# Two transformer layers: split-precision attention, gated feed-forward, rotary attention, routed experts

A Trainium2 kernel in raw Bass, and a series of changes to it. Each change is traced through the code, then its result is given.

The kernel runs as a series of phases, each with at most one program per engine, and semaphores order the engines. `project_phase` normalises the tokens, multiplies them by the projection weights, splits each query and key result into three bfloat16 parts on the scalar, vector and Pool engines, and stores the parts to DRAM from the sync engine. The sync engine then copies groups of four heads from DRAM into rotating sets of stacks, counted by `s_ld`; the tensor engine forms scores from a stack, the scalar engine takes exponentials, and the tensor engine sums them against the values in PSUM. `s_av` counts finished sums and tells the sync and Pool engines when a set may be refilled. Merge, feed-forward, routing and expert phases follow on the tokens kept in `X`.

## The inputs

The reference program's inputs, by name, type and shape:

~~~text
L0_attn_z: float32 [4, 1024, 128]
L0_attn_W_qkv: float32 [384, 128]
L0_ffn_w_gate: float32 [352, 128]
L0_ffn_w_up: float32 [352, 128]
L0_ffn_w_down: float32 [128, 352]
L1_attn_w_qkv: float32 [384, 128]
L1_attn_w_out: float32 [128, 128]
L1_attn_b_out: float32 [128]
L1_ffn_router_w: float32 [128, 8]
L1_ffn_w1: float32 [8, 128, 512]
L1_ffn_w2: float32 [8, 512, 128]
L1_ffn_bias: float32 [1, 1, 128]
~~~

## The kernel

This version passes the check below. Parts that the changes do not touch are left out, as marked.

~~~python
from contextlib import ExitStack
import numpy as np
import concourse.bass as bass
from concourse import mybir
F32 = mybir.dt.float32
BF16 = mybir.dt.bfloat16
I32 = mybir.dt.int32
U32 = mybir.dt.uint32
ALU = mybir.AluOpType
ACT = mybir.ActivationFunctionType
AX = mybir.AxisListType
B, N, D = 4, 1024, 128
H, DH = 16, 8
P = 128
TOK = B * N
T = TOK // P
TB = N // P
CH = 512
NCH = TOK // CH
TC = CH // P
HG = 4
G = B * H // HG
VH = DH + 1
VW = 32
PARTS = 3
KR = PARTS * PARTS * DH
SCALE = float(DH) ** -0.5
I = 352
FC = [(0, 128), (128, 128), (256, 96)]
QB = 16
E = 8
F = 512
FE = F // P
CAP = TOK // E
SLOTS = 2 * E * CAP
EPS = 1e-5
EXP_BITS = 0x7F800000
HALF_MAGIC = 1.5 * 2.0 ** 22
NUDGE = 1.0 - 2.0 ** -24
MASKED = -1.0e30
# ... lines 41 to 51 left out
class Program:
    def __init__(self, nc, ctx):
        self.nc, self.ctx = nc, ctx
        self.X = ctx.enter_context(nc.sbuf_tensor("X", [P, T, D], F32))
        self.ident = ctx.enter_context(nc.sbuf_tensor("ident", [P, P], F32))
        self.identb = ctx.enter_context(nc.sbuf_tensor("identb", [P, P], BF16))
        self.maskb = ctx.enter_context(nc.sbuf_tensor("maskb", [P, P], BF16))
        self.qs = nc.dram_tensor("q_parts", [PARTS, B * D, N], BF16, kind="Internal").ap()
        self.ks = nc.dram_tensor("k_parts", [PARTS, B * D, N], BF16, kind="Internal").ap()
        self.qr = nc.dram_tensor("q_rot_parts", [PARTS, B * D, N], BF16, kind="Internal").ap()
        self.kr = nc.dram_tensor("k_rot_parts", [PARTS, B * D, N], BF16, kind="Internal").ap()
        self.taken = nc.dram_tensor("tokens_taken", [SLOTS, D], F32, kind="Internal").ap()
        self.made = nc.dram_tensor("tokens_made", [SLOTS, D], F32, kind="Internal").ap()
def load_phase(p, x):
    nc = p.nc
    with ExitStack() as c:
        s_x = c.enter_context(nc.semaphore("x_loaded"))
        s_c = c.enter_context(nc.semaphore("constants_made"))
        block = c.enter_context(nc.Block())
        @block.sync
        def _(sp):
            xv = x.rearrange("b (t p) d -> p (b t) d", p=P)
            for b in range(B):
                sp.dma_start(p.X[:, b * TB:(b + 1) * TB, :], xv[:, b * TB:(b + 1) * TB, :]).then_inc(s_x, 16)
            sp.wait_ge(s_x, 16 * B)
        @block.gpsimd
        def _(pool):
            ch = Chain(pool, s_c)
            ch.inc(pool.memset(p.ident[:, :], 0.0))
            ch.inc(pool.memset(p.identb[:, :], 0.0))
            ch.link(pool.memset(p.maskb[:, :], MASKED))
            for m in (p.ident, p.identb):
                ch.inc(pool.affine_select(out=m[:, :], in_=m[:, :], compare_op=ALU.not_equal, fill=1.0,
                                          base=0, pattern=[[-1, P]], channel_multiplier=1))
            ch.inc(pool.affine_select(out=p.maskb[:, :], in_=p.maskb[:, :], compare_op=ALU.is_gt, fill=0.0,
                                      base=0, pattern=[[-1, P]], channel_multiplier=1))
# ... lines 88 to 103 left out
NORM_AT = 2 * T + 1
NORM_OUT = NORM_AT + 2
def norm_sqrt(act, sem, at, rstd, s_std):
    act.wait_ge(sem, at)
    act.activation(rstd[:, :], rstd[:, :], ACT.Sqrt).then_inc(s_std, 1)
def project_phase(p, w_qkv, rotary, stacks):
    nc = p.nc
    tag = "p0_" if rotary is None else "p1_"
    kinds = 4 if rotary is not None else 2
    RING = 3
    STORES = 6
    with ExitStack() as c:
        def sb(name, shape, dt=F32):
            return c.enter_context(nc.sbuf_tensor(tag + name, shape, dt))
        def sem(name):
            return c.enter_context(nc.semaphore(name))
        stats, mv, rstd = sb("stats", [P, T, 6]), sb("mv", [P, T, 2]), sb("rstd", [P, T])
        xn, xt = sb("xn", [P, T, D]), sb("xt", [P, TOK])
        raw, w = sb("raw", [P, 3, D]), sb("w", [P, 5, D])
        rest = sb("rest", [P, RING, CH])
        part = sb("part", [P, STORES, PARTS, CH], BF16)
        if rotary is not None:
            rot, rot2, tab = sb("rot", [P, RING, CH]), sb("rot2", [P, CH]), sb("tab", [P, 2, N])
        psT = [c.enter_context(nc.psum_tensor(tag + f"psT{i}", [P, CH], F32)) for i in range(2)]
        psQ = [c.enter_context(nc.psum_tensor(tag + f"psQ{i}", [P, 2, CH], F32)) for i in range(RING)]
# ... lines 129 to 132 left out
        s_tab = sem("tables_loaded")
        s_w, s_wt, s_wk = sem("weights_loaded"), sem("weights_turned"), sem("weights_kept")
        s_vk = sem("values_kept")
        s_st = [sem(f"parts_stored{i}") for i in range(STORES)]
        block = c.enter_context(nc.Block())
        dst = [p.qs, p.ks, p.qr, p.kr]
        units = [(ci, k) for ci in range(NCH) for k in range(kinds)]
        U = len(units)
        KEPT = 1 if rotary is None else 5
# ... lines 142 to 150 left out
        def _(pe):
# ... lines 152 to 154 left out
            ins.then_inc(s_wt, 1)
            def bank(u):
                if u >= 2:
                    pe.wait_ge(s_tk, u - 1)
# ... lines 159 to 167 left out
            for ci in range(NCH):
# ... lines 169 to 172 left out
                for k in range(kinds):
                    u = ci * kinds + k
                    if u >= RING:
                        pe.wait_ge(s_rest, u - RING + 1)
                    ins = pe.matmul(psQ[u % RING][:, 0, :], w[:, k % 2, :], rhs, start=True, stop=True)
                    if k >= 2:
# ... lines 179 to 186 left out
        def _(act):
            act.wait_ge(s_wt, 1)
            if rotary is None:
                act.activation(w[:, 0:3, :].rearrange("p c (h d) -> p c h d", d=DH),
                               psQ[0][:, 0, 0:3 * D].rearrange("p (h c d) -> p c h d", c=3, d=DH),
                               ACT.Copy).then_inc(s_wk, 1)
            else:
                act.activation(w[:, 0:3, :], psQ[0][:, 0, 0:3 * D].rearrange("p (c e) -> p c e", c=3),
                               ACT.Copy).then_inc(s_wk, 1)
                for k in range(2):
                    src = psQ[0][:, 0, k * D:(k + 1) * D].rearrange("p (a two) -> p a two", two=2)
                    to = w[:, 3 + k, :].rearrange("p (a two) -> p a two", two=2)
                    act.activation(to[:, :, 0:1], src[:, :, 1:2], ACT.Copy).then_inc(s_wk, 1)
                    act.activation(to[:, :, 1:2], src[:, :, 0:1], ACT.Copy).then_inc(s_wk, 1)
            norm_sqrt(act, s_d, NORM_AT, rstd, s_std)
            def keep_inputs(ci):
                act.wait_ge(s_t, use["x", ci] + 1)
                act.activation(xt[:, ci * CH:(ci + 1) * CH], psT[use["x", ci] % 2][:, :], ACT.Copy).then_inc(s_tk, 1)
            def keep_values(ci):
                act.wait_ge(s_t, use["v", ci] + 1)
                b, at = ci * CH // N, ci * CH % N // P
                act.activation(stacks.values[:, b * HG:(b + 1) * HG, at:at + TC, :].rearrange("p g t w -> p t g w"),
                               psT[use["v", ci] % 2][:, :].rearrange("p (t g w) -> p t g w", t=TC, g=HG),
                               ACT.Copy).then_inc(s_tk, 1)
                if ci == N // CH - 1:
                    act.wait_ge(s_tk, use["v", ci] + 1)
                    act.sem_inc(s_vk, 1)
            def second_part(u):
                act.wait_ge(s_rest, u + 1)
                act.activation(part[:, u % STORES, 1, :], rest[:, u % RING, :], ACT.Copy).then_inc(s_p1, 1)
            keep_inputs(0)
            for u, (ci, k) in enumerate(units):
                if k == 0 and ci + 1 < NCH:
                    keep_inputs(ci + 1)
                if u >= STORES:
                    act.wait_ge(s_st[u % STORES], 16 * (u // STORES))
                if k < 2:
                    act.wait_ge(s_q, u + 1)
                    src = psQ[u % RING][:, 0, :]
                else:
                    act.wait_ge(s_rot, rotated(u) + 1)
                    src = rot[:, u % RING, :]
                act.activation(part[:, u % STORES, 0, :], src, ACT.Copy).then_inc(s_p0, 1)
                if u >= 1:
                    second_part(u - 1)
                if k == kinds - 1:
# ... lines 233 to 235 left out
        def _(dve):
            ch = Chain(dve, s_d)
            norm_steps(p, dve, ch, stats, mv, rstd, xn, s_std)
            if rotary is not None:
                dve.wait_ge(s_tab, 32)
            def rotate(u, at):
                dve.wait_ge(s_q, u + 1)
                n = rotated(u)
                if n:
                    dve.wait_ge(s_rot, n)
                dve.tensor_tensor(rot[:, u % RING, :], psQ[u % RING][:, 0, :], tab[:, 0, at:at + CH],
                                  ALU.mult).then_inc(s_mul, 1)
                dve.tensor_tensor(rot2[:, :], psQ[u % RING][:, 1, :], tab[:, 1, at:at + CH], ALU.mult).then_inc(s_mul, 1)
                dve.wait_ge(s_mul, 2 * (n + 1))
                dve.tensor_tensor(rot[:, u % RING, :], rot[:, u % RING, :], rot2[:, :], ALU.add).then_inc(s_rot, 1)
            def take_rest(u):
                dve.wait_ge(s_p0, u + 1)
                if u >= RING:
                    dve.wait_ge(s_p2, u - RING + 1)
                src = psQ[u % RING][:, 0, :] if u % kinds < 2 else rot[:, u % RING, :]
                dve.tensor_tensor(rest[:, u % RING, :], src, part[:, u % STORES, 0, :], ALU.subtract).then_inc(s_rest, 1)
            for u, (ci, k) in enumerate(units):
                if k >= 2:
                    rotate(u, ci * CH % N)
# ... lines 260 to 263 left out
        def _(pool):
            if rotary is None:
                stacks.clear(pool)
            for u in range(U):
                pool.wait_ge(s_p1, u + 1)
                pool.tensor_tensor(part[:, u % STORES, 2, :], rest[:, u % RING, :], part[:, u % STORES, 1, :],
                                   ALU.subtract).then_inc(s_p2, 1)
            pool.wait_ge(s_vk, 1)
            pool.wait_ge(stacks.s_clear, stacks.CLEARS)
            for st in range(stacks.sets):
                stacks.fill(pool, st, st)
        @block.sync
        def _(sp):
            sp.dma_start(raw[:, :, :], w_qkv.rearrange("(t p) d -> p t d", p=P)).then_inc(s_w, 16)
            if rotary is not None:
                sp.dma_start(tab[:, 0, :], rotary[0]).then_inc(s_tab, 16)
                sp.dma_start(tab[:, 1, :], rotary[1]).then_inc(s_tab, 16)
            first_group = stacks.copies(0, 0)
            BATCH = (N // CH) * kinds
            AFTER = BATCH + 1
            SHARE = -(-len(first_group) // (U - AFTER))
            for u, (ci, k) in enumerate(units):
                b, at = ci * CH // N, ci * CH % N
                sp.wait_ge(s_p2, u + 1)
                sp.dma_start(dst[k][:, b * D:(b + 1) * D, at:at + CH].rearrange("j p n -> p j n"),
                             part[:, u % STORES, :, :]).then_inc(s_st[u % STORES], 16)
                if u >= AFTER:
                    if u == AFTER:
                        for i in range(STORES):
                            sp.wait_ge(s_st[i], 16 * len(range(i, u + 1, STORES)))
                        sp.wait_ge(stacks.s_clear, stacks.CLEARS)
                    for to, src in first_group[:SHARE]:
                        sp.dma_start(to, src).then_inc(stacks.s_ld[0], 16)
                    del first_group[:SHARE]
            for i in range(STORES):
                sp.wait_ge(s_st[i], 16 * len(range(i, U, STORES)))
class Stacks:
    def __init__(self, p, c, tag, sources, sets, shifted):
        nc = p.nc
        self.p, self.sources, self.sets, self.shifted = p, sources, sets, shifted
        self.stacks = [[c.enter_context(nc.sbuf_tensor(f"{tag}stack{n}_{i}", [P, HG, N], BF16)) for i in range(sets)]
                       for n in range(len(sources))]
        self.values = c.enter_context(nc.sbuf_tensor(f"{tag}values", [P, G, TB, HG * DH], F32))
        self.v = [c.enter_context(nc.sbuf_tensor(f"{tag}v{i}", [P, TB, HG, VH], F32)) for i in range(sets)]
        self.s_ld = [c.enter_context(nc.semaphore(f"stacks_loaded{i}")) for i in range(sets)]
        self.s_clear = c.enter_context(nc.semaphore("stacks_cleared"))
        self.s_v = c.enter_context(nc.semaphore("values_filled"))
        self.CLEARS = sets * (len(sources) + 1)
        self.LOAD = 16 * PARTS * PARTS * len(sources)
    def clear(self, pool):
        for i in range(self.sets):
            for n, stack in enumerate(self.stacks):
                pool.memset(stack[i][:, :, :], 1.0 if self.shifted and n % 2 else 0.0).then_inc(self.s_clear, 1)
            pool.memset(self.v[i][:, :, :, :], 1.0).then_inc(self.s_clear, 1)
    def fill(self, pool, st, g):
        pool.tensor_copy(self.v[st][:, :, :, 0:DH], self.values[:, bass.ds(g, 1), :, :].rearrange(
            "p o t (h d) -> p (o t) h d", d=DH)).then_inc(self.s_v, 1)
    def copies(self, st, g):
        todo = []
        for n, (stack, src) in enumerate(zip(self.stacks, self.sources)):
# ... lines 324 to 329 left out
        return todo
    def load(self, sp, st, g):
        for dst, src in self.copies(st, g):
            sp.dma_start(dst, src).then_inc(self.s_ld[st], 16)
def softmax_phase(p, O, stacks):
    nc = p.nc
    SETS = stacks.sets
    UNITS = 2 * (TB // 2) * HG
    QUADS = UNITS // HG
    LOAD = stacks.LOAD
    (q, k), v, s_ld = stacks.stacks, stacks.v, stacks.s_ld
    MMS = HG * TB * 2
    LEAD = 2 * HG
    with ExitStack() as c:
        def sb(name, shape, dt=F32):
            return c.enter_context(nc.sbuf_tensor(name, shape, dt))
        def sem(name):
            return c.enter_context(nc.semaphore(name))
# ... lines 348 to 352 left out
        psS = [c.enter_context(nc.psum_tensor(f"psS{i}", [P, 2, CH], F32)) for i in range(2)]
        psM = [c.enter_context(nc.psum_tensor(f"psM{i}", [P, CH], F32)) for i in range(3)]
        psO = c.enter_context(nc.psum_tensor("psO", [P, CH], F32))
# ... lines 356 to 363 left out
        READS = MMS + 1
        TURN = MMS % 3
        assert TURN == 1
        @block.tensor
        def _(pe):
            pe.sem_inc(s_av, 2)
            def max_mm(st, m, base):
                pe.wait_ge(s_r, base + (m if m > 2 else min(m + 1, 2)))
                pe.matmul(psM[m % 3][:, :], q[st][:, m // (2 * TB), m // 2 % TB * P:(m // 2 % TB + 1) * P],
                          k[st][:, m // (2 * TB), m % 2 * CH:(m % 2 + 1) * CH],
                          start=True, stop=True).then_inc(s_m, 1)
            assert MMS == 2 * UNITS
            def max_turn(count):
                pe.wait_ge(s_mc, count)
                pe.transpose(psM[TURN][0:HG * TB, 0:P], nm[:, :], p.ident[:, :]).then_inc(s_m, 1)
            def av(st, quad, half):
                cq, jp = quad // (TB // 2), quad % (TB // 2)
                for h in range(HG):
                    ins = pe.matmul(psO[VW * h:VW * h + VH, :], v[st][:, 2 * jp + half, h, :],
                                    pr[quad % 2][:, h, half, :], start=(jp == 0 and half == 0),
                                    stop=(jp == TB // 2 - 1 and half == 1), skip_group_check=True)
                if half == 1:
                    ins.then_inc(s_av, 1)
            def exp_group(gi, st, following, ahead, loaded=None):
                for u in range(UNITS):
                    quad, h = u // HG, u % HG
                    cq, jp = quad // (TB // 2), quad % (TB // 2)
                    if u == 0:
                        pe.wait_ge(s_sh, (gi + 1) * (16 * PARTS))
                    pe.wait_ge(s_e, gi * UNITS + (u + 1))
                    for jj in range(2):
                        j = 2 * jp + jj
# ... lines 396 to 400 left out
                    else:
                        if h == 0 and ahead is not None:
                            pe.wait_ge(s_ld[ahead], loaded)
                        turn = [(ahead, m, (gi + 2) * READS) for m in ((0, 1), (2,), (3,), (4,))[h] if ahead is not None]
                    for x in turn[:1]:
                        max_mm(*x)
                    if u >= HG and h in (1, 2):
# ... lines 408 to 410 left out
                        if h == 1:
                            pe.wait_ge(s_e, gi * UNITS + (quad * HG + 2))
                            if before % (TB // 2) == 0:
                                pe.wait_ge(s_ev, gi * 2 + (before // (TB // 2) + 1))
                        av(st, before, h - 1)
                    for x in turn[1:]:
# ... lines 417 to 419 left out
                if ahead is not None:
                    for m in range(5, LEAD):
                        max_mm(ahead, m, (gi + 2) * READS)
                pe.wait_ge(s_e, gi * UNITS + (UNITS + 2))
                av(st, QUADS - 1, 0)
                av(st, QUADS - 1, 1)
            pe.wait_ge(s_oz, 1)
            pe.wait_ge(s_ld[0], LOAD)
            for m in range(MMS):
                max_mm(0, m, 0)
            max_turn(1)
            pe.wait_ge(s_ld[1], LOAD)
            for m in range(LEAD):
                max_mm(1, m, READS)
            ROUNDS = (G - 1) // SETS - 1
# ... lines 435 to 441 left out
        def _(act):
            act.sem_inc(s_e, 2)
            act.sem_inc(s_ev, 1)
            def keep(gi, cq):
                act.wait_ge(s_av, gi * QUADS + ((cq + 1) * (TB // 2) + 2))
                act.activation(O[:, bass.ds(gi, 1), cq * CH:(cq + 1) * CH], psO[:, :].unsqueeze(1),
                               ACT.Copy).then_inc(s_ev, 1)
            def group(gi, first=False):
                for u in range(UNITS):
                    quad, h = u // HG, u % HG
                    if h == 0:
                        act.wait_ge(s_av, gi * QUADS + (quad + 1))
                    act.wait_ge(s_s, gi * UNITS + (u + 1))
                    act.activation(pr[quad % 2][:, h, :, :], psS[u % 2][:, :, :], ACT.Exp, scale=SCALE).then_inc(s_e, 1)
                    if u == 1 and not first:
                        keep(gi - 1, 1)
                    if u == (TB // 2) * HG + 3:
                        keep(gi, 0)
            group(0, True)
            with act.Fori(0, G - 1) as i:
                group(i + 1)
            keep(G - 1, 1)
        @block.vector
        def _(dve):
            dve.memset(psO[:, :], 0.0).then_inc(s_oz, 1)
            dve.sem_inc(s_r, 2)
            def group(g, first=False):
                if not first:
                    dve.wait_ge(s_mc, g)
                for m in range(MMS):
                    dve.wait_ge(s_m, g * READS + (m + 1))
                    dve.tensor_reduce(mh[:, m // 2, m % 2:m % 2 + 1], psM[m % 3][:, :], AX.X, ALU.max).then_inc(s_r, 1)
                dve.wait_ge(s_r, g * READS + (MMS + 2))
                dve.tensor_reduce(nm[:, :], mh[:, :, :], AX.X, ALU.max, negate=True).then_inc(s_mc, 1)
                dve.wait_ge(s_m, g * READS + READS)
                if not first:
                    dve.wait_ge(s_sh, g * (16 * PARTS))
                tp = psM[TURN][0:HG * TB, 0:P]
                dve.tensor_copy(shp[:, 0, :], tp).then_inc(s_shp, 1)
                dve.wait_ge(s_shp, g * 3 + 1)
                dve.tensor_tensor(ra[:, :], tp, shp[:, 0, :], ALU.subtract).then_inc(s_r, 1)
                dve.wait_ge(s_r, g * READS + (READS + 2))
                dve.tensor_copy(shp[:, 1, :], ra[:, :]).then_inc(s_shp, 1)
                dve.wait_ge(s_shp, g * 3 + 2)
                dve.tensor_tensor(shp[:, 2, :], ra[:, :], shp[:, 1, :], ALU.subtract).then_inc(s_shp, 1)
            group(0, True)
            with dve.Fori(0, G - 1) as i:
                group(i + 1)
        @block.gpsimd
        def _(pool):
            def fill(st, g):
                pool.wait_ge(s_av, g * QUADS + (2 - (SETS - 1) * QUADS))
                stacks.fill(pool, st, g)
            with pool.Fori(1, G // SETS) as i:
                for st in range(SETS):
                    fill(st, i * SETS + st)
            fill(0, G - 1)
        @block.sync
        def _(sp):
            def shift(st, g):
                sp.wait_ge(s_shp, g * 3 + 3)
                for j in range(PARTS):
                    sp.dma_start(q[st][KR + j:KR + j + 1, :, :].rearrange("o h (t n) -> o (h t) n", t=TB),
                                 shp[:, j, :]).then_inc(s_sh, 16)
            def over(g):
                sp.wait_ge(s_av, g * QUADS + (QUADS + 2))
            for st in range(1, SETS):
                stacks.load(sp, st, st)
            shift(0, 0)
            with sp.Fori(0, (G - 1) // SETS - 1) as i:
                for s in range(SETS):
                    shift((s + 1) % SETS, i * SETS + (s + 1))
                    over(i * SETS + s)
                    stacks.load(sp, s, i * SETS + (s + SETS))
            last = G - 1 - SETS
            shift(1, last + 1)
            over(last)
            stacks.load(sp, 0, G - 1)
            shift(2, last + 2)
            shift(0, last + 3)
def causal_phase(p, O, den, stacks):
    nc = p.nc
    pairs = [(cq, jp) for cq in range(2) for jp in range((cq + 1) * (TB // 4))]
    QUADS = len(pairs)
    NDEN = HG * TB
    seq, d = [], 0
    for n in range(QUADS):
# ... lines 529 to 534 left out
    U = len(seq)
    assert U % 3 == 2 and QUADS % 2 == 0
    at = {s: n for n, s in enumerate(seq)}
    summed = {at["num", n + 1, half + 1]: (n, half) for n in range(QUADS - 1) for half in range(2)}
    summed.update({U - 2: (QUADS - 1, 0), U - 1: (QUADS - 1, 1)})
    LOAD, v, s_ld = stacks.LOAD, stacks.v, stacks.s_ld
    with ExitStack() as c:
        def sb(name, shape, dt=F32):
            return c.enter_context(nc.sbuf_tensor(name, shape, dt))
        def sem(name):
            return c.enter_context(nc.semaphore(name))
        pr = [sb(f"cprobs{i}", [P, HG, 2, CH]) for i in range(2)]
        ex = [sb(f"exps{i}", [P, 2, CH]) for i in range(2)]
        psS = [c.enter_context(nc.psum_tensor(f"cpsS{i}", [P, 2, CH], F32)) for i in range(3)]
        psO = [c.enter_context(nc.psum_tensor(f"cpsO{i}", [P, CH], F32)) for i in range(2)]
# ... lines 550 to 553 left out
        block = c.enter_context(nc.Block())
        def first_column(cq, j):
            return max(0, j - TC * cq) * P
        @block.tensor
        def _(pe):
            pe.sem_inc(s_av, 2)
            def av(st, n, half):
                cq, jp = pairs[n]
                j = 2 * jp + half
                a = first_column(cq, j)
                for h in range(HG):
                    ins = pe.matmul(psO[cq][VW * h:VW * h + VH, a:CH], v[st][:, j, h, :],
                                    pr[n % 2][:, h, half, a:CH], start=(j == 0),
                                    stop=(j == TC * (cq + 1) - 1), skip_group_check=True)
                if half == 1:
                    ins.then_inc(s_av, 1)
            def group(st, gi, loaded):
                q, k, qr, kr = (s[st] for s in stacks.stacks)
                pe.wait_ge(s_ld[st], loaded)
                for u, (kind, x, y) in enumerate(seq):
                    pe.wait_ge(s_e, gi * U + (u if u > 2 else min(u + 1, 2)))
                    if kind == "den":
                        for kh in range(2):
                            ins = pe.matmul(psS[u % 3][:, kh, :], q[:, x, y * P:(y + 1) * P],
                                            k[:, x, kh * CH:(kh + 1) * CH], start=True, stop=True)
                    else:
                        cq, jp = pairs[x]
                        a = first_column(cq, 2 * jp)
                        for jj in range(2):
                            j = 2 * jp + jj
                            diagonal = first_column(cq, j) if j >= TC * cq else None
                            ins = pe.matmul(psS[u % 3][:, jj, a:CH], kr[:, y, j * P:(j + 1) * P],
                                            qr[:, y, cq * CH + a:(cq + 1) * CH], start=True,
                                            stop=diagonal is None, skip_group_check=True)
                            if diagonal is not None:
                                ins = pe.matmul(psS[u % 3][:, jj, diagonal:diagonal + P], p.identb[:, :],
                                                p.maskb[:, :], start=False, stop=True, skip_group_check=True)
                    ins.then_inc(s_s, 1)
                    if u in summed:
                        n, half = summed[u]
                        if n == 0 and half == 0:
                            pe.wait_ge(stacks.s_v, gi + 1)
                        if half == 0:
                            pe.wait_ge(s_e, gi * U + (at["num", n, HG - 1] + 3))
                            if pairs[n][1] == 0:
                                pe.wait_ge(s_ev, gi * 2 + (pairs[n][0] + 1))
                        av(st, n, half)
            pe.wait_ge(s_oz, 2)
            with pe.Fori(0, G // 2) as i:
# ... lines 603 to 605 left out
        def _(act):
            act.sem_inc(s_e, 2)
            def group(gi):
                for u, (kind, x, y) in enumerate(seq):
                    if kind == "num" and y == 0:
                        act.wait_ge(s_av, gi * QUADS + (x + 1))
                    if kind == "den":
                        act.wait_ge(s_ds, gi * NDEN + (x * TB + y + 1))
                    act.wait_ge(s_s, gi * U + (u + 1))
                    if kind == "den":
                        act.activation(ex[y % 2][:, :, :], psS[u % 3][:, :, :], ACT.Exp, scale=SCALE).then_inc(s_e, 1)
                    else:
                        a = first_column(pairs[x][0], 2 * pairs[x][1])
                        act.activation(pr[x % 2][:, y, :, a:CH], psS[u % 3][:, :, a:CH], ACT.Exp,
                                       scale=SCALE).then_inc(s_e, 1)
            with act.Fori(0, G) as i:
                group(i)
        @block.vector
        def _(dve):
            for i in range(2):
                dve.memset(psO[i][:, :], 0.0).then_inc(s_oz, 1)
            dve.sem_inc(s_ds, 2)
            dve.sem_inc(s_ev, 2)
            def keep(gi, cq):
                last = max(n for n in range(QUADS) if pairs[n][0] == cq)
                dve.wait_ge(s_av, gi * QUADS + (last + 3))
                dve.tensor_copy(O[:, bass.ds(gi, 1), cq * CH:(cq + 1) * CH],
                                psO[cq][:, :].unsqueeze(1)).then_inc(s_ev, 1)
            def group(gi, first=False):
                for u, (kind, x, y) in enumerate(seq):
                    if kind == "den":
                        dve.wait_ge(s_e, gi * U + (u + 3))
                        dve.tensor_reduce(den[:, bass.ds(gi * NDEN + (y * HG + x), 1)], ex[y % 2][:, :, :],
                                          AX.XY, ALU.add).then_inc(s_ds, 1)
                    if (kind, x, y) == ("num", 1, 0) and not first:
                        keep(gi - 1, 1)
                    if (kind, x, y) == ("num", 3, 0):
                        keep(gi, 0)
# ... lines 644 to 648 left out
        def _(pool):
            with pool.Fori(1, G // 2) as i:
                for st in range(2):
                    pool.wait_ge(s_av, i * (2 * QUADS) + (2 + (st - 1) * QUADS))
                    stacks.fill(pool, st, i * 2 + st)
        @block.sync
        def _(sp):
            stacks.load(sp, 1, 1)
            with sp.Fori(0, G // 2 - 1) as i:
                for s in range(2):
                    sp.wait_ge(s_av, i * (2 * QUADS) + ((s + 1) * QUADS + 2))
                    stacks.load(sp, s, i * 2 + (s + 2))
def turned_sums(pe, p, O, t, bank):
    for hg in range(HG):
        ins = pe.transpose(bank[:, hg * P:(hg + 1) * P], O[:, t // TB * HG + hg, t % TB * P:(t % TB + 1) * P],
                           p.ident[:, :])
    return ins
def merge0_phase(p, O):
    nc = p.nc
    RING = 4
    with ExitStack() as c:
        rd = c.enter_context(nc.sbuf_tensor("m0_rden", [P, RING, H], F32))
        y = c.enter_context(nc.sbuf_tensor("m0_y", [P, RING, H, DH], F32))
        ps = [c.enter_context(nc.psum_tensor(f"m0_ps{i}", [P, CH], F32)) for i in range(RING)]
        s_t = c.enter_context(nc.semaphore("sums_turned"))
        s_d = c.enter_context(nc.semaphore("dve_steps"))
        s_y = c.enter_context(nc.semaphore("sums_divided"))
        block = c.enter_context(nc.Block())
        @block.tensor
        def _(pe):
            for t in range(T):
                if t >= RING:
                    pe.wait_ge(s_y, t - RING + 1)
                turned_sums(pe, p, O, t, ps[t % RING]).then_inc(s_t, 1)
        @block.vector
        def _(dve):
            ch = Chain(dve, s_d)
            for t0 in range(0, T, 2):
                for t in (t0, t0 + 1):
                    dve.wait_ge(s_t, t + 1)
                    v = ps[t % RING][:, :].rearrange("p (h w) -> p h w", w=VW)
                    n = ch.inc(dve.reciprocal(rd[:, t % RING, :], v[:, :, DH]))
                dve.wait_ge(s_d, n)
                for t in (t0, t0 + 1):
                    v = ps[t % RING][:, :].rearrange("p (h w) -> p h w", w=VW)
                    dve.tensor_tensor(y[:, t % RING, :, :], v[:, :, 0:DH], bc(rd[:, t % RING, :], DH),
                                      ALU.mult).then_inc(s_y, 1)
                dve.wait_ge(s_y, t0 + 2)
                for t in (t0, t0 + 1):
                    ch.inc(dve.tensor_tensor(p.X[:, t, :], p.X[:, t, :],
                                             y[:, t % RING, :, :].rearrange("p h d -> p (h d)"), ALU.add))
# ... lines 700 to 712 left out
def ffn_phase(p, w_gate, w_up, w_down, stacks):
    nc = p.nc
    XC = 8
    HC = TC
    NH = T // HC
    RING = 3
    LEAD = 3
    with ExitStack() as c:
        def sb(name, shape, dt=F32):
            return c.enter_context(nc.sbuf_tensor(name, shape, dt))
        def sem(name):
            return c.enter_context(nc.semaphore(name))
# ... lines 725 to 736 left out
        psT = [c.enter_context(nc.psum_tensor(f"f_psT{i}", [P, CH], F32)) for i in range(2)]
        psG = [c.enter_context(nc.psum_tensor(f"f_psG{i}", [P, CH], F32)) for i in range(2)]
        psU = [c.enter_context(nc.psum_tensor(f"f_psU{i}", [P, CH], F32)) for i in range(2)]
        psD = [c.enter_context(nc.psum_tensor(f"f_psD{i}", [P, CH], F32)) for i in range(2)]
# ... lines 741 to 765 left out
        def _(sp):
            sp.dma_start(rawd[:, :], w_down).then_inc(s_w, 16)
            for k, w in enumerate((w_gate, w_up)):
                sp.dma_start(raw[:, 3 * k:3 * k + 2, :], w[0:2 * P, :].rearrange("(t q) d -> q t d", q=P)).then_inc(s_w, 16)
            sp.wait_ge(s_z, 2)
            for k, w in enumerate((w_gate, w_up)):
                sp.dma_start(raw[0:FC[2][1], 3 * k + 2, :], w[2 * P:I, :]).then_inc(s_w, 16)
# ... lines 773 to 913 left out
def merge1_phase(p, O, den, w_out, b_out):
    nc = p.nc
    RING = 2
    with ExitStack() as c:
        rd = c.enter_context(nc.sbuf_tensor("m1_rden", [P, G * HG * TB], F32))
        y = c.enter_context(nc.sbuf_tensor("m1_y", [P, T, D], F32))
        yt = c.enter_context(nc.sbuf_tensor("m1_yt", [P, RING, CH], F32))
        bias = c.enter_context(nc.sbuf_tensor("m1_bias", [P, D], F32))
        raw, wo = [c.enter_context(nc.sbuf_tensor(n, [P, D], F32)) for n in ("m1_raw", "m1_wo")]
        psO = [c.enter_context(nc.psum_tensor(f"m1_psO{i}", [P, CH], F32)) for i in range(RING)]
        psY = [c.enter_context(nc.psum_tensor(f"m1_psY{i}", [P, CH], F32)) for i in range(RING)]
        psX = [c.enter_context(nc.psum_tensor(f"m1_psX{i}", [P, CH], F32)) for i in range(RING)]
        s_b = c.enter_context(nc.semaphore("bias_loaded"))
        s_w = c.enter_context(nc.semaphore("weights_loaded"))
        s_wt = c.enter_context(nc.semaphore("weights_turned"))
        s_wk = c.enter_context(nc.semaphore("weights_kept"))
        s_t = c.enter_context(nc.semaphore("sums_turned"))
        s_d = c.enter_context(nc.semaphore("dve_start"))
        s_y = c.enter_context(nc.semaphore("sums_divided"))
        s_yt = c.enter_context(nc.semaphore("quotients_turned"))
        s_yk = c.enter_context(nc.semaphore("quotients_kept"))
        s_o = c.enter_context(nc.semaphore("out_made"))
        s_x = c.enter_context(nc.semaphore("x_added"))
        block = c.enter_context(nc.Block())
        @block.sync
        def _(sp):
            sp.dma_start(bias[:, :], b_out.unsqueeze(0).broadcast_to([P, D])).then_inc(s_b, 16)
            sp.dma_start(raw[:, :], w_out).then_inc(s_w, 16)
        @block.vector
        def _(dve):
            dve.reciprocal(rd[:, :], den[:, :]).then_inc(s_d, 1)
            dve.wait_ge(s_b, 16)
            dve.tensor_tensor(p.X[:, :, :], p.X[:, :, :], bias[:, :].unsqueeze(1).broadcast_to([P, T, D]),
                              ALU.add).then_inc(s_d, 1)
            dve.wait_ge(s_d, 2)
            rv = rd[:, :].rearrange("p (b a t h) -> p b t a h", b=B, a=HG, t=TB)
            def add_out(ci):
                dve.wait_ge(s_o, ci + 1)
                xs = p.X[:, ci * TC:(ci + 1) * TC, :].rearrange("p t d -> p (t d)")
                dve.tensor_tensor(xs, xs, psX[ci % RING][:, :], ALU.add).then_inc(s_x, 1)
            for t in range(T):
                dve.wait_ge(s_t, t + 1)
                r = rv[:, t // TB, t % TB, :, :].unsqueeze(3).broadcast_to([P, HG, HG, DH])
                dve.tensor_tensor(y[:, t, :].rearrange("p (a h d) -> p a h d", a=HG, d=DH),
                                  psO[t % RING][:, :].rearrange("p (a h w) -> p a h w", a=HG, w=VW)[:, :, :, 0:DH], r,
                                  ALU.mult).then_inc(s_y, 1)
                if t % TC == TC - 1 and t >= 2 * TC:
                    add_out(t // TC - 2)
            add_out(NCH - 2)
            add_out(NCH - 1)
        @block.scalar
        def _(act):
            act.wait_ge(s_wt, 1)
            act.activation(wo[:, :], psX[1][:, 0:D], ACT.Copy).then_inc(s_wk, 1)
            for ci in range(NCH):
                act.wait_ge(s_yt, ci + 1)
                if ci >= RING:
                    act.wait_ge(s_o, ci - RING + 1)
                act.activation(yt[:, ci % RING, :], psY[ci % RING][:, :], ACT.Copy).then_inc(s_yk, 1)
# ... lines 973 to 999 left out
def route_phase(p, xn, slots, weights, router):
    nc = p.nc
    TE = T * E
    with ExitStack() as c:
        def sb(name, shape, dt=F32):
            return c.enter_context(nc.sbuf_tensor(name, shape, dt))
        def sem(name):
            return c.enter_context(nc.semaphore(name))
# ... lines 1008 to 1023 left out
        psT = [c.enter_context(nc.psum_tensor(f"r_psT{i}", [P, CH], F32)) for i in range(2)]
        psL = c.enter_context(nc.psum_tensor("r_psL", [P, CH], F32))
        psP = c.enter_context(nc.psum_tensor("r_psP", [P, CH], F32))
# ... lines 1027 to 1031 left out
        def _(sp):
            sp.dma_start(rw[:, :], router).then_inc(s_w, 16)
        @block.gpsimd
        def _(pool):
            ch = Chain(pool, s_c)
            ch.inc(pool.memset(ones[:, :], 1.0))
            ch.inc(pool.memset(tri[:, :], 1.0))
            ch.link(pool.iota(ids_i[:, :], pattern=[[1, E]], base=0, channel_multiplier=0))
            ch.inc(pool.tensor_copy(ids[:, :], ids_i[:, :]))
            ch.inc(pool.affine_select(out=tri[:, :], in_=tri[:, :], compare_op=ALU.is_gt, fill=0.0,
                                      base=0, pattern=[[1, P]], channel_multiplier=-1))
# ... lines 1043 to 1067 left out
        def _(act):
            norm_sqrt(act, s_d, NORM_AT, rstd, s_std)
            for ci in range(NCH):
                act.wait_ge(s_tr, ci + 1)
                act.activation(xt[:, ci * CH:(ci + 1) * CH], psT[ci % 2][:, :], ACT.Copy).then_inc(s_xt, 1)
            act.wait_ge(s_d, 3 * T + 2 + 2)
            act.activation(ex[:, :, :], ex[:, :, :], ACT.Exp).then_inc(s_ex, 1)
# ... lines 1075 to 1112 left out
def expert_phase(p, xn, slots, weights, w1, w2, bias, out):
    nc = p.nc
    NS = 2 * E
    with ExitStack() as c:
        def sb(name, shape, dt=F32):
            return c.enter_context(nc.sbuf_tensor(name, shape, dt))
        def sem(name):
            return c.enter_context(nc.semaphore(name))
# ... lines 1121 to 1128 left out
        psT = [c.enter_context(nc.psum_tensor(f"e_psT{i}", [P, CH], F32)) for i in range(2)]
        psH = [c.enter_context(nc.psum_tensor(f"e_psH{i}", [P, 2, CH], F32)) for i in range(2)]
        psY = [c.enter_context(nc.psum_tensor(f"e_psY{i}", [P, CH], F32)) for i in range(2)]
# ... lines 1132 to 1144 left out
        def _(pool):
            for k in range(2):
                for t in range(T):
                    pool.indirect_dma_start(p.taken[:, :], bass.IndirectOffsetOnAxis(ap=slots[:, k, t:t + 1], axis=0),
                                            xn[:, t, :], None, bounds_check=SLOTS - 1,
                                            oob_is_err=False).then_inc(s_sc[k], 16)
            pool.memset(back[:, :, :, :], 0.0).then_inc(s_cl, 1)
            pool.wait_ge(s_cl, 1)
            for k in range(2):
                for i in range(2):
                    pool.wait_ge(s_st[i], 16 * (E // 2) * (k + 1))
                for t in range(T):
                    pool.indirect_dma_start(back[:, k, t, :], None, p.made[0:(k + 1) * E * CAP, :],
                                            bass.IndirectOffsetOnAxis(ap=slots[:, k, t:t + 1], axis=0),
                                            bounds_check=(k + 1) * E * CAP - 1, oob_is_err=False
                                            ).then_inc(s_bk[2 * k + t // (T // 2)], 16)
# ... lines 1161 to 1261 left out
        def _(act):
            act.sem_inc(s_g, 2)
            def gelu(st, s, first=False):
                if not first:
                    act.wait_ge(s_y, s - 1)
                for f2 in range(2):
                    act.wait_ge(s_h, s * 2 + (f2 + 1))
                    act.activation(ht[st][:, 2 * f2:2 * f2 + 2, :], psH[f2][:, :, :],
                                   ACT.Gelu_apprx_tanh).then_inc(s_g, 1)
            gelu(0, 0, True)
            gelu(1, 1, True)
            with act.Fori(1, NS // 2) as i:
                for st in range(2):
                    gelu(st, i * 2 + st)
# ... lines 1276 to 1312 left out
def build(nc, ins, outs):
    (z, w_qkv0, w_gate, w_up, w_down, w_qkv1, w_out, b_out, router, w1, w2, bias, cos, sin) = ins
    with ExitStack() as ctx:
        p = Program(nc, ctx)
        load_phase(p, z)
        with ExitStack() as c0:
            stacks = Stacks(p, c0, "plain_", (p.qs, p.ks), 3, True)
            project_phase(p, w_qkv0, None, stacks)
            with ExitStack() as c:
                O = c.enter_context(nc.sbuf_tensor("sums0", [P, G, N], F32))
                softmax_phase(p, O, stacks)
                merge0_phase(p, O)
        with ExitStack() as c0:
# ... lines 1326 to 1328 left out
            with ExitStack() as c:
                O = c.enter_context(nc.sbuf_tensor("sums1", [P, G, N], F32))
                den = c.enter_context(nc.sbuf_tensor("den", [P, G * HG * TB], F32))
                causal_phase(p, O, den, stacks)
                merge1_phase(p, O, den, w_out, b_out)
        with ExitStack() as c:
            xn = c.enter_context(nc.sbuf_tensor("tokens_normed", [P, T, D], F32))
            slots = c.enter_context(nc.sbuf_tensor("slots", [P, 2, T], U32))
            weights = c.enter_context(nc.sbuf_tensor("weights", [P, 2, T], F32))
            route_phase(p, xn, slots, weights, router)
            expert_phase(p, xn, slots, weights, w1, w2, bias, outs[0])
def rotary_tables():
# ... lines 1341 to 1346 left out
    return (np.ascontiguousarray(np.tile(cos, (1, H)).T), np.ascontiguousarray(np.tile(sin, (1, H)).T))
_INS = ['L0_attn_z', 'L0_attn_W_qkv', 'L0_ffn_w_gate', 'L0_ffn_w_up', 'L0_ffn_w_down', 'L1_attn_w_qkv',
        'L1_attn_w_out', 'L1_attn_b_out', 'L1_ffn_router_w', 'L1_ffn_w1', 'L1_ffn_w2', 'L1_ffn_bias']
def kernel(**inputs):
# ... lines 1351 to 1356 left out
    ins = [nc.dram_tensor(n, a.shape, mybir.dt.from_np(a.dtype), kind="ExternalInput").ap() for n, a in arrays.items()]
    out = nc.dram_tensor("out_x", (B, N, D), F32, kind="ExternalOutput").ap()
# ... lines 1359 to 1362 left out
~~~

## The check

Each version is built for the chip and then run in the instruction-level simulator with its race detector on. The run must end, and the outputs must be finite and agree with the reference within bounds. A version can fail by a data race (a PSUM bank conflict among them), a semaphore race, a deadlock, NaN or inf, wrong values, a read of memory that it has not written, or a refusal by the build. The simulator fills memory that was never written with NaN and refuses most reads of bytes that still belong to an earlier tile.

## Change 1, to the kernel above

~~~diff
--- before.py
+++ after.py
@@ -121,7 +121,7 @@
         xn, xt = sb("xn", [P, T, D]), sb("xt", [P, TOK])
         raw, w = sb("raw", [P, 3, D]), sb("w", [P, 5, D])
         rest = sb("rest", [P, RING, CH])
-        part = sb("part", [P, STORES, PARTS, CH], BF16)
+        part = sb("part", [P, RING, PARTS, CH], BF16)
         if rotary is not None:
             rot, rot2, tab = sb("rot", [P, RING, CH]), sb("rot2", [P, CH]), sb("tab", [P, 2, N])
         psT = [c.enter_context(nc.psum_tensor(tag + f"psT{i}", [P, CH], F32)) for i in range(2)]
@@ -133,7 +133,7 @@
         s_tab = sem("tables_loaded")
         s_w, s_wt, s_wk = sem("weights_loaded"), sem("weights_turned"), sem("weights_kept")
         s_vk = sem("values_kept")
-        s_st = [sem(f"parts_stored{i}") for i in range(STORES)]
+        s_st = [sem(f"parts_stored{i}") for i in range(RING)]
         block = c.enter_context(nc.Block())
         dst = [p.qs, p.ks, p.qr, p.kr]
         units = [(ci, k) for ci in range(NCH) for k in range(kinds)]
@@ -213,20 +213,20 @@
                     act.sem_inc(s_vk, 1)
             def second_part(u):
                 act.wait_ge(s_rest, u + 1)
-                act.activation(part[:, u % STORES, 1, :], rest[:, u % RING, :], ACT.Copy).then_inc(s_p1, 1)
+                act.activation(part[:, u % RING, 1, :], rest[:, u % RING, :], ACT.Copy).then_inc(s_p1, 1)
             keep_inputs(0)
             for u, (ci, k) in enumerate(units):
                 if k == 0 and ci + 1 < NCH:
                     keep_inputs(ci + 1)
-                if u >= STORES:
-                    act.wait_ge(s_st[u % STORES], 16 * (u // STORES))
+                if u >= RING:
+                    act.wait_ge(s_st[u % RING], 16 * (u // RING))
                 if k < 2:
                     act.wait_ge(s_q, u + 1)
                     src = psQ[u % RING][:, 0, :]
                 else:
                     act.wait_ge(s_rot, rotated(u) + 1)
                     src = rot[:, u % RING, :]
-                act.activation(part[:, u % STORES, 0, :], src, ACT.Copy).then_inc(s_p0, 1)
+                act.activation(part[:, u % RING, 0, :], src, ACT.Copy).then_inc(s_p0, 1)
                 if u >= 1:
                     second_part(u - 1)
                 if k == kinds - 1:
@@ -253,7 +253,7 @@
                 if u >= RING:
                     dve.wait_ge(s_p2, u - RING + 1)
                 src = psQ[u % RING][:, 0, :] if u % kinds < 2 else rot[:, u % RING, :]
-                dve.tensor_tensor(rest[:, u % RING, :], src, part[:, u % STORES, 0, :], ALU.subtract).then_inc(s_rest, 1)
+                dve.tensor_tensor(rest[:, u % RING, :], src, part[:, u % RING, 0, :], ALU.subtract).then_inc(s_rest, 1)
             for u, (ci, k) in enumerate(units):
                 if k >= 2:
                     rotate(u, ci * CH % N)
@@ -266,7 +266,7 @@
                 stacks.clear(pool)
             for u in range(U):
                 pool.wait_ge(s_p1, u + 1)
-                pool.tensor_tensor(part[:, u % STORES, 2, :], rest[:, u % RING, :], part[:, u % STORES, 1, :],
+                pool.tensor_tensor(part[:, u % RING, 2, :], rest[:, u % RING, :], part[:, u % RING, 1, :],
                                    ALU.subtract).then_inc(s_p2, 1)
             pool.wait_ge(s_vk, 1)
             pool.wait_ge(stacks.s_clear, stacks.CLEARS)
@@ -286,17 +286,19 @@
                 b, at = ci * CH // N, ci * CH % N
                 sp.wait_ge(s_p2, u + 1)
                 sp.dma_start(dst[k][:, b * D:(b + 1) * D, at:at + CH].rearrange("j p n -> p j n"),
-                             part[:, u % STORES, :, :]).then_inc(s_st[u % STORES], 16)
+                             part[:, u % RING, :, :]).then_inc(s_st[u % RING], 16)
                 if u >= AFTER:
                     if u == AFTER:
-                        for i in range(STORES):
-                            sp.wait_ge(s_st[i], 16 * len(range(i, u + 1, STORES)))
+                        for i in range(RING):
+                            sp.wait_ge(s_st[i], 16 * len(range(i, u + 1, RING)))
                         sp.wait_ge(stacks.s_clear, stacks.CLEARS)
                     for to, src in first_group[:SHARE]:
                         sp.dma_start(to, src).then_inc(stacks.s_ld[0], 16)
                     del first_group[:SHARE]
-            for i in range(STORES):
-                sp.wait_ge(s_st[i], 16 * len(range(i, U, STORES)))
+            for st in range(1, stacks.sets):
+                stacks.load(sp, st, st)
+            for i in range(RING):
+                sp.wait_ge(s_st[i], 16 * len(range(i, U, RING)))
 class Stacks:
     def __init__(self, p, c, tag, sources, sets, shifted):
         nc = p.nc
@@ -505,8 +507,6 @@
                                  shp[:, j, :]).then_inc(s_sh, 16)
             def over(g):
                 sp.wait_ge(s_av, g * QUADS + (QUADS + 2))
-            for st in range(1, SETS):
-                stacks.load(sp, st, st)
             shift(0, 0)
             with sp.Fori(0, (G - 1) // SETS - 1) as i:
                 for s in range(SETS):
@@ -653,7 +653,6 @@
                     stacks.fill(pool, st, i * 2 + st)
         @block.sync
         def _(sp):
-            stacks.load(sp, 1, 1)
             with sp.Fori(0, G // 2 - 1) as i:
                 for s in range(2):
                     sp.wait_ge(s_av, i * (2 * QUADS) + ((s + 1) * QUADS + 2))
~~~

The change cuts `part` and the `s_st` semaphores from `STORES` to `RING` slots and moves the first loads of the later stack sets from the attention phases into `project_phase`. Two things are to be checked: whether the `s_st` waits keep each `part` slot unwritten until its store has landed, and whether the moved loads start only after their source rows are stored and their stacks cleared.

Before writing part 0 of unit `u`, the scalar engine runs `act.wait_ge(s_st[u % RING], 16 * (u // RING))`. The slot has had `u // RING` earlier users, and each store adds 16. The store of `u - 3` is issued once `s_p2` reaches `u - 2`, behind that unit's own slot wait, so one store per semaphore is in flight and the full count means it has landed. Part 1 comes later in the scalar program, and part 2 follows `s_p1`, so the wait guards all three parts. It can be met, because `second_part(u - 3)` runs in iteration `u - 2`.

The moved `stacks.load(sp, st, st)` stands after the unit loop. Groups 1 and 2 lie in batch 0, since `b * HG:(b + 1) * HG` gives each batch four groups. Units 0 to 3 (plain) or 0 to 7 (rotary) store that batch. The waits at `u == AFTER` cover units through 5 or 9 and all `CLEARS` memsets, and the loads follow them. Both attention phases drop these loads, so each set receives its first group once.

Verdict: it passes the check.

Result: the version passed the check.

## Change 2, on top of change 1

~~~diff
--- before.py
+++ after.py
@@ -111,7 +111,6 @@
     tag = "p0_" if rotary is None else "p1_"
     kinds = 4 if rotary is not None else 2
     RING = 3
-    STORES = 6
     with ExitStack() as c:
         def sb(name, shape, dt=F32):
             return c.enter_context(nc.sbuf_tensor(tag + name, shape, dt))
@@ -278,10 +277,10 @@
             if rotary is not None:
                 sp.dma_start(tab[:, 0, :], rotary[0]).then_inc(s_tab, 16)
                 sp.dma_start(tab[:, 1, :], rotary[1]).then_inc(s_tab, 16)
-            first_group = stacks.copies(0, 0)
+            first_groups = [(st, to, src) for st in range(stacks.sets) for to, src in stacks.copies(st, st)]
             BATCH = (N // CH) * kinds
             AFTER = BATCH + 1
-            SHARE = -(-len(first_group) // (U - AFTER))
+            SHARE = -(-len(first_groups) // (U - AFTER))
             for u, (ci, k) in enumerate(units):
                 b, at = ci * CH // N, ci * CH % N
                 sp.wait_ge(s_p2, u + 1)
@@ -292,11 +291,9 @@
                         for i in range(RING):
                             sp.wait_ge(s_st[i], 16 * len(range(i, u + 1, RING)))
                         sp.wait_ge(stacks.s_clear, stacks.CLEARS)
-                    for to, src in first_group[:SHARE]:
-                        sp.dma_start(to, src).then_inc(stacks.s_ld[0], 16)
-                    del first_group[:SHARE]
-            for st in range(1, stacks.sets):
-                stacks.load(sp, st, st)
+                    for st, to, src in first_groups[:SHARE]:
+                        sp.dma_start(to, src).then_inc(stacks.s_ld[st], 16)
+                    del first_groups[:SHARE]
             for i in range(RING):
                 sp.wait_ge(s_st[i], 16 * len(range(i, U, RING)))
 class Stacks:
~~~

The change deletes `STORES` and spreads the first loads of all stack sets over the later units of `project_phase`, in one list, `first_groups`, taken `SHARE` at a time. Two things are to be checked: whether the loop issues every entry of `first_groups` with its own set's `s_ld`, and whether the rows each copy reads have landed by the wait at `u == AFTER`.

`first_groups` holds `stacks.copies(st, st)` for every set, and each entry carries its `st`. Three plain sets of 18 copies make 54 entries. `U` is 16 and `AFTER` is 5, so units 5 to 15 give 11 turns. `SHARE` is 54 / 11 rounded up, 5, and 55 places hold all 54. The same rounding makes `SHARE * (U - AFTER)` reach the list's length in the rotary pass, with 32 units and `AFTER` 9. Each copy adds 16 to `stacks.s_ld[st]`, so every plain set ends at 288, which is `LOAD`, the count that `pe.wait_ge(s_ld[1], LOAD)` awaits.

Groups 0, 1 and 2 lie in batch 0, because `b * HG:(b + 1) * HG` gives a batch four groups. Plain units 0 to 3 store its rows. At unit 5 six stores have been issued, two per slot, and the sync engine waits for 32 on each of three `s_st` semaphores, which is every increment issued. It then waits for nine clears. All copies come after these waits, and later stores write other batches' rows.

Verdict: it passes the check.

Result: the version passed the check.

## Change 3, to the kernel above

~~~diff
--- before.py
+++ after.py
@@ -521,8 +521,13 @@
             shift(0, last + 3)
 def causal_phase(p, O, den, stacks):
     nc = p.nc
-    pairs = [(cq, jp) for cq in range(2) for jp in range((cq + 1) * (TB // 4))]
-    QUADS = len(pairs)
+    quads = []
+    for cq in range(2):
+        quads += [(cq, [[(j, 0, 0)], [(j + 1, 1, 0)]]) for j in range(0, TC * cq, 2)]
+        j = TC * cq
+        quads.append((cq, [[(j, 0, 0)], [(j + 1, 1, 0), (j + 3, 1, CH - P)]]))
+        quads.append((cq, [[(j + 2, 0, 0)]]))
+    QUADS = len(quads)
     NDEN = HG * TB
     seq, d = [], 0
     for n in range(QUADS):
@@ -535,8 +540,8 @@
     U = len(seq)
     assert U % 3 == 2 and QUADS % 2 == 0
     at = {s: n for n, s in enumerate(seq)}
-    summed = {at["num", n + 1, half + 1]: (n, half) for n in range(QUADS - 1) for half in range(2)}
-    summed.update({U - 2: (QUADS - 1, 0), U - 1: (QUADS - 1, 1)})
+    summed = {at["num", n + 1, half + 1]: (n, half) for n in range(QUADS - 1) for half in range(len(quads[n][1]))}
+    summed[U - 2] = (QUADS - 1, 0)
     LOAD, v, s_ld = stacks.LOAD, stacks.v, stacks.s_ld
     with ExitStack() as c:
         def sb(name, shape, dt=F32):
@@ -558,14 +563,15 @@
         def _(pe):
             pe.sem_inc(s_av, 2)
             def av(st, n, half):
-                cq, jp = pairs[n]
-                j = 2 * jp + half
-                a = first_column(cq, j)
-                for h in range(HG):
-                    ins = pe.matmul(psO[cq][VW * h:VW * h + VH, a:CH], v[st][:, j, h, :],
-                                    pr[n % 2][:, h, half, a:CH], start=(j == 0),
-                                    stop=(j == TC * (cq + 1) - 1), skip_group_check=True)
-                if half == 1:
+                cq, halves = quads[n]
+                for i, (j, bank, to) in enumerate(halves[half]):
+                    a = first_column(cq, j)
+                    last = n == QUADS - 1 or quads[n + 1][0] != cq
+                    for h in range(HG):
+                        ins = pe.matmul(psO[cq][VW * h:VW * h + VH, a:CH], v[st][:, j, h, :],
+                                        pr[n % 2][:, h, bank, to:to + CH - a], start=(j == 0), stop=last,
+                                        skip_group_check=True)
+                if half == len(halves) - 1:
                     ins.then_inc(s_av, 1)
             def group(st, gi, loaded):
                 q, k, qr, kr = (s[st] for s in stacks.stacks)
@@ -577,16 +583,15 @@
                             ins = pe.matmul(psS[u % 3][:, kh, :], q[:, x, y * P:(y + 1) * P],
                                             k[:, x, kh * CH:(kh + 1) * CH], start=True, stop=True)
                     else:
-                        cq, jp = pairs[x]
-                        a = first_column(cq, 2 * jp)
-                        for jj in range(2):
-                            j = 2 * jp + jj
-                            diagonal = first_column(cq, j) if j >= TC * cq else None
-                            ins = pe.matmul(psS[u % 3][:, jj, a:CH], kr[:, y, j * P:(j + 1) * P],
+                        cq, halves = quads[x]
+                        for j, bank, to in sum(halves, []):
+                            a = first_column(cq, j)
+                            diagonal = j >= TC * cq
+                            ins = pe.matmul(psS[u % 3][:, bank, to:to + CH - a], kr[:, y, j * P:(j + 1) * P],
                                             qr[:, y, cq * CH + a:(cq + 1) * CH], start=True,
-                                            stop=diagonal is None, skip_group_check=True)
-                            if diagonal is not None:
-                                ins = pe.matmul(psS[u % 3][:, jj, diagonal:diagonal + P], p.identb[:, :],
+                                            stop=not diagonal, skip_group_check=True)
+                            if diagonal:
+                                ins = pe.matmul(psS[u % 3][:, bank, to:to + P], p.identb[:, :],
                                                 p.maskb[:, :], start=False, stop=True, skip_group_check=True)
                     ins.then_inc(s_s, 1)
                     if u in summed:
@@ -595,8 +600,8 @@
                             pe.wait_ge(stacks.s_v, gi + 1)
                         if half == 0:
                             pe.wait_ge(s_e, gi * U + (at["num", n, HG - 1] + 3))
-                            if pairs[n][1] == 0:
-                                pe.wait_ge(s_ev, gi * 2 + (pairs[n][0] + 1))
+                            if n == 0 or quads[n - 1][0] != quads[n][0]:
+                                pe.wait_ge(s_ev, gi * 2 + (quads[n][0] + 1))
                         av(st, n, half)
             pe.wait_ge(s_oz, 2)
             with pe.Fori(0, G // 2) as i:
@@ -615,9 +620,11 @@
                     if kind == "den":
                         act.activation(ex[y % 2][:, :, :], psS[u % 3][:, :, :], ACT.Exp, scale=SCALE).then_inc(s_e, 1)
                     else:
-                        a = first_column(pairs[x][0], 2 * pairs[x][1])
-                        act.activation(pr[x % 2][:, y, :, a:CH], psS[u % 3][:, :, a:CH], ACT.Exp,
-                                       scale=SCALE).then_inc(s_e, 1)
+                        lone = len(quads[x][1]) == 1
+                        width = CH - first_column(quads[x][0], quads[x][1][0][0][0])
+                        banks, columns = (1, width) if lone else (2, CH)
+                        act.activation(pr[x % 2][:, y, 0:banks, 0:columns], psS[u % 3][:, 0:banks, 0:columns],
+                                       ACT.Exp, scale=SCALE).then_inc(s_e, 1)
             with act.Fori(0, G) as i:
                 group(i)
         @block.vector
@@ -627,7 +634,7 @@
             dve.sem_inc(s_ds, 2)
             dve.sem_inc(s_ev, 2)
             def keep(gi, cq):
-                last = max(n for n in range(QUADS) if pairs[n][0] == cq)
+                last = max(n for n in range(QUADS) if quads[n][0] == cq)
                 dve.wait_ge(s_av, gi * QUADS + (last + 3))
                 dve.tensor_copy(O[:, bass.ds(gi, 1), cq * CH:(cq + 1) * CH],
                                 psO[cq][:, :].unsqueeze(1)).then_inc(s_ev, 1)
~~~

The change regroups the key blocks of `causal_phase` into `quads`, packs two diagonal blocks into one PSUM bank, and sums the last quad at unit `U - 2`. Two things are to be checked: whether the `start` flags in a shared `psS` bank leave both blocks' scores intact, and whether the `s_e` wait at `U - 2` needs only units whose matmuls are already issued.

In quad 0, bank 1 of `psS` takes key block 1 in columns 0 to 383 and block 3 in columns 384 to 511. Each score matmul has `start=True`, and its mask matmul follows directly. Block 3's start clears the bank's written-bits but, as the Trainium skill's "PSUM — Partial Sum Buffer" states, not its data, and block 1's mask is already added. Both blocks stay intact.

The sum at `U - 2` waits for the exponential of `("num", 5, 3)`. `QUADS` is six as in the kernel above, whose sum at `U - 2` takes the same wait, so that unit's matmuls are already issued.

Quad 5 has one half, so `av(st, 5, 0)` gives group 0's sixth `s_av` increment: 2 + 6 = 8. The sync engine awaits exactly `(s + 1) * QUADS + 2` = 8 before `stacks.load(sp, s, i * 2 + (s + 2))` refills set 0. The last `"num"` unit is thus issued by `U - 2`, so unit `U - 1` is a `"den"` unit; it follows in the tensor program and reads `q` of set 0. The increment does not cover those matmuls, so group 2's rows can overwrite the `q` stack beneath them.

Verdict: it fails with a data race.

Result: the version failed with a data race.

~~~text
RaceCondition: Single-core race (core 0)
WRITE(rotary_stack0_0) without proper synchronization with prior op READ(rotary_stack0_0) which is PE instruction #3903, but this WRITE is only synchronized with PE instructions through #3901. The current op is SDMA packets on HWDGE queue of SP (qSPDynamicHW) engines 0,1,2,3,4,5,6,7 (#469 on engine 0).
Prior Instruction I-7147 :  PE Matmult out=[dt.float32@cpsS1_set+512:[[1024, 128], [1, 512]]] in=[dt.bfloat16@rotary_stack1_0_set+3584:[[4096, 128], [1, 512]], dt.bfloat16@rotary_stack0_0_set+3968:[[4096, 128], [1, 128]]] start_tensor_calc=True stop_tensor_calc=True tile_size=(128, 128) tile_position=(0, 0)  update:S[cscores_made]++1
[cut]
~~~

## Change 4, to the kernel above

~~~diff
--- before.py
+++ after.py
@@ -521,8 +521,13 @@
             shift(0, last + 3)
 def causal_phase(p, O, den, stacks):
     nc = p.nc
-    pairs = [(cq, jp) for cq in range(2) for jp in range((cq + 1) * (TB // 4))]
-    QUADS = len(pairs)
+    quads = []
+    for cq in range(2):
+        quads += [(cq, [[(j, 0, 0)], [(j + 1, 1, 0)]]) for j in range(0, TC * cq, 2)]
+        j = TC * cq
+        quads.append((cq, [[(j, 0, 0)], [(j + 1, 1, 0), (j + 3, 1, CH - P)]]))
+        quads.append((cq, [[(j + 2, 0, 0)]]))
+    QUADS = len(quads)
     NDEN = HG * TB
     seq, d = [], 0
     for n in range(QUADS):
@@ -535,8 +540,8 @@
     U = len(seq)
     assert U % 3 == 2 and QUADS % 2 == 0
     at = {s: n for n, s in enumerate(seq)}
-    summed = {at["num", n + 1, half + 1]: (n, half) for n in range(QUADS - 1) for half in range(2)}
-    summed.update({U - 2: (QUADS - 1, 0), U - 1: (QUADS - 1, 1)})
+    summed = {at["num", n + 1, half + 1]: (n, half) for n in range(QUADS - 1) for half in range(len(quads[n][1]))}
+    summed[U - 1] = (QUADS - 1, 0)
     LOAD, v, s_ld = stacks.LOAD, stacks.v, stacks.s_ld
     with ExitStack() as c:
         def sb(name, shape, dt=F32):
@@ -558,14 +563,15 @@
         def _(pe):
             pe.sem_inc(s_av, 2)
             def av(st, n, half):
-                cq, jp = pairs[n]
-                j = 2 * jp + half
-                a = first_column(cq, j)
-                for h in range(HG):
-                    ins = pe.matmul(psO[cq][VW * h:VW * h + VH, a:CH], v[st][:, j, h, :],
-                                    pr[n % 2][:, h, half, a:CH], start=(j == 0),
-                                    stop=(j == TC * (cq + 1) - 1), skip_group_check=True)
-                if half == 1:
+                cq, halves = quads[n]
+                for i, (j, bank, to) in enumerate(halves[half]):
+                    a = first_column(cq, j)
+                    last = n == QUADS - 1 or quads[n + 1][0] != cq
+                    for h in range(HG):
+                        ins = pe.matmul(psO[cq][VW * h:VW * h + VH, a:CH], v[st][:, j, h, :],
+                                        pr[n % 2][:, h, bank, to:to + CH - a], start=(j == 0), stop=last,
+                                        skip_group_check=True)
+                if half == len(halves) - 1:
                     ins.then_inc(s_av, 1)
             def group(st, gi, loaded):
                 q, k, qr, kr = (s[st] for s in stacks.stacks)
@@ -577,16 +583,15 @@
                             ins = pe.matmul(psS[u % 3][:, kh, :], q[:, x, y * P:(y + 1) * P],
                                             k[:, x, kh * CH:(kh + 1) * CH], start=True, stop=True)
                     else:
-                        cq, jp = pairs[x]
-                        a = first_column(cq, 2 * jp)
-                        for jj in range(2):
-                            j = 2 * jp + jj
-                            diagonal = first_column(cq, j) if j >= TC * cq else None
-                            ins = pe.matmul(psS[u % 3][:, jj, a:CH], kr[:, y, j * P:(j + 1) * P],
+                        cq, halves = quads[x]
+                        for j, bank, to in sum(halves, []):
+                            a = first_column(cq, j)
+                            diagonal = j >= TC * cq
+                            ins = pe.matmul(psS[u % 3][:, bank, to:to + CH - a], kr[:, y, j * P:(j + 1) * P],
                                             qr[:, y, cq * CH + a:(cq + 1) * CH], start=True,
-                                            stop=diagonal is None, skip_group_check=True)
-                            if diagonal is not None:
-                                ins = pe.matmul(psS[u % 3][:, jj, diagonal:diagonal + P], p.identb[:, :],
+                                            stop=not diagonal, skip_group_check=True)
+                            if diagonal:
+                                ins = pe.matmul(psS[u % 3][:, bank, to:to + P], p.identb[:, :],
                                                 p.maskb[:, :], start=False, stop=True, skip_group_check=True)
                     ins.then_inc(s_s, 1)
                     if u in summed:
@@ -595,8 +600,8 @@
                             pe.wait_ge(stacks.s_v, gi + 1)
                         if half == 0:
                             pe.wait_ge(s_e, gi * U + (at["num", n, HG - 1] + 3))
-                            if pairs[n][1] == 0:
-                                pe.wait_ge(s_ev, gi * 2 + (pairs[n][0] + 1))
+                            if n == 0 or quads[n - 1][0] != quads[n][0]:
+                                pe.wait_ge(s_ev, gi * 2 + (quads[n][0] + 1))
                         av(st, n, half)
             pe.wait_ge(s_oz, 2)
             with pe.Fori(0, G // 2) as i:
@@ -615,9 +620,11 @@
                     if kind == "den":
                         act.activation(ex[y % 2][:, :, :], psS[u % 3][:, :, :], ACT.Exp, scale=SCALE).then_inc(s_e, 1)
                     else:
-                        a = first_column(pairs[x][0], 2 * pairs[x][1])
-                        act.activation(pr[x % 2][:, y, :, a:CH], psS[u % 3][:, :, a:CH], ACT.Exp,
-                                       scale=SCALE).then_inc(s_e, 1)
+                        lone = len(quads[x][1]) == 1
+                        width = CH - first_column(quads[x][0], quads[x][1][0][0][0])
+                        banks, columns = (1, width) if lone else (2, CH)
+                        act.activation(pr[x % 2][:, y, 0:banks, 0:columns], psS[u % 3][:, 0:banks, 0:columns],
+                                       ACT.Exp, scale=SCALE).then_inc(s_e, 1)
             with act.Fori(0, G) as i:
                 group(i)
         @block.vector
@@ -627,7 +634,7 @@
             dve.sem_inc(s_ds, 2)
             dve.sem_inc(s_ev, 2)
             def keep(gi, cq):
-                last = max(n for n in range(QUADS) if pairs[n][0] == cq)
+                last = max(n for n in range(QUADS) if quads[n][0] == cq)
                 dve.wait_ge(s_av, gi * QUADS + (last + 3))
                 dve.tensor_copy(O[:, bass.ds(gi, 1), cq * CH:(cq + 1) * CH],
                                 psO[cq][:, :].unsqueeze(1)).then_inc(s_ev, 1)
~~~

The change regroups the key blocks of `causal_phase` into `quads`, packs two diagonal blocks into one PSUM bank, and sums the last quad at unit `U - 1`. Two things are to be checked: whether `av` pairs each column range of `pr` with the right block of `v` and columns of `psO`, and whether the `s_e` and `s_av` waits around the sum at `U - 1` can all be met.

Scores of block `j` go to `psS[u % 3][:, bank, to:to + CH - a]` from queries `cq * CH + a` on, so column `to + c` is query `a + c`. The exponential keeps bank and column. In two-bank quads all 512 columns are written, the packed bank taking 384 and then 128; the lone block has 256. `av` reads `pr[n % 2][:, h, bank, to:to + CH - a]` with `v[st][:, j, h, :]` into columns `a:CH` of `psO[cq]`, the same pairing. Each key block that a `cq` needs appears once in its quads, and block 0, which carries `start`, comes first with `a` = 0.

At `U - 1` the `s_e` wait needs the initial 2 and the exponentials through `("num", 5, 3)`. All the group's score matmuls precede this sum in the tensor program, so the scalar engine can supply them.

`half == len(halves) - 1` fires once per quad, so `s_av` gains six a group. After group 0 it is 8, the sync engine's `(s + 1) * QUADS + 2`. That increment follows the group's last stack read, and matmuls complete in program order, so the refill overwrites nothing in use.

Verdict: it passes the check.

Result: the version passed the check.
